# Rework of the adapter-weight (W2) stage: operands of the tile matmul exchanged, results turned on the Vector engine, and bias addition merged into a per-tile step among the LSTM weight preparation

A Trainium2 kernel in raw Bass, reviewed for correctness before it was run.

## The reference

~~~python
import numpy as np
import jax
import jax.numpy as jnp
def _softmax(x, axis=-1):
    return jax.nn.softmax(x, axis=axis)
def _gelu(x):
    return jax.nn.gelu(x, approximate=True)
def _silu(x):
    return jax.nn.silu(x)
def _sigmoid(x):
    return jax.nn.sigmoid(x)
def _layernorm(x, axis=-1, eps=1e-05):
    m = jnp.mean(x, axis=axis, keepdims=True)
    v = jnp.var(x, axis=axis, keepdims=True)
    return (x - m) / jnp.sqrt(v + eps)
def _scatter_add(tgt, idx, src, axis=0):
    return tgt.at[idx].add(src)
def _segment_sum(src, seg, n):
    return jax.ops.segment_sum(src, seg, n)
kernel_name = 'mk_cond_resid_d2_seqx_r2_6c9119'
def setup_inputs(seed: int=0):
    np.random.seed(seed)
    _w = jnp.asarray
    def _rec_inputs():
        import jax
        import jax.numpy as jnp
        _rk = jax.random.key(seed)
        x = -0.0003929 + 0.9999 * jax.random.normal(jax.random.fold_in(_rk, 1), (8, 1024, 512), jnp.float32)
        _lenS = 1024 - jax.random.randint(jax.random.fold_in(_rk, 7), (8,), 0, max(1, 1024 // 4) + 1, jnp.int32)
        _lenS2 = 1024 - jax.random.randint(jax.random.fold_in(_rk, 8), (8,), 0, max(1, 1024 // 4) + 1, jnp.int32)
        cond_1024 = 0.00386106 + 1.00199 * jax.random.normal(jax.random.fold_in(_rk, 11), (8, 512), jnp.float32)
        return (x, cond_1024)
    x, cond_1024 = _rec_inputs()
    def _L0_cond_setup():
        import jax, jax.numpy as jnp
        import numpy as np
        RANK = 8
        LN_EPS = 1e-05
        key = jax.random.key(seed)
        ks = jax.random.split(key, 8)
        B, T, D = (16, 512, 512)
        A = 512
        I = 512
        OUT = D * RANK * 4
        s = 0.02
        return {'x': jax.random.normal(ks[0], (B, T, D), jnp.float32), 'ada_emb': jax.random.normal(ks[1], (B, A), jnp.float32), 'base_up': jax.random.normal(ks[2], (D, D), jnp.float32) * s, 'base_down': jax.random.normal(ks[3], (D, D), jnp.float32) * s, 'ln_gamma': jnp.ones((A,), jnp.float32), 'ln_beta': jnp.zeros((A,), jnp.float32), 'W1': jax.random.normal(ks[4], (A, I), jnp.float32) / np.sqrt(A), 'bias1': jnp.zeros((I,), jnp.float32), 'W2': jax.random.normal(ks[5], (I, OUT), jnp.float32) / np.sqrt(I), 'bias2': jnp.zeros((OUT,), jnp.float32)}
    _L0_cond_all = _L0_cond_setup()
    _L0_cond_in = {k: v for k, v in _L0_cond_all.items() if k in ('base_up', 'base_down', 'ln_gamma', 'ln_beta', 'W1', 'bias1', 'W2', 'bias2')}
    del _L0_cond_all
    def _L1_cond_setup():
        import jax, jax.numpy as jnp
        import numpy as np
        import math
        D = 512
        H = 512
        key = jax.random.key(seed)
        k1, k2, k3, k4 = jax.random.split(key, 4)
        x = jax.random.normal(k1, (64, 256, D), dtype=jnp.float32)
        h0 = jax.random.normal(k2, (64, H), dtype=jnp.float32)
        Wx = jax.random.normal(k3, (D, 4 * H), dtype=jnp.float32) / math.sqrt(D)
        Wh = jax.random.normal(k4, (H, 4 * H), dtype=jnp.float32) / math.sqrt(H)
        b = jnp.zeros((4 * H,), dtype=jnp.float32)
        return {'x': x, 'h0': h0, 'Wx': Wx, 'Wh': Wh, 'b': b}
    _L1_cond_all = _L1_cond_setup()
    _L1_cond_in = {k: v for k, v in _L1_cond_all.items() if k in ('Wx', 'Wh', 'b')}
    del _L1_cond_all
    return {'x': x, 'cond_1024': cond_1024, 'L0_cond_base_up': _L0_cond_in['base_up'], 'L0_cond_base_down': _L0_cond_in['base_down'], 'L0_cond_ln_gamma': _L0_cond_in['ln_gamma'], 'L0_cond_ln_beta': _L0_cond_in['ln_beta'], 'L0_cond_W1': _L0_cond_in['W1'], 'L0_cond_bias1': _L0_cond_in['bias1'], 'L0_cond_W2': _L0_cond_in['W2'], 'L0_cond_bias2': _L0_cond_in['bias2'], 'L1_cond_Wx': _L1_cond_in['Wx'], 'L1_cond_Wh': _L1_cond_in['Wh'], 'L1_cond_b': _L1_cond_in['b']}
def reference(x, cond_1024, L0_cond_base_up, L0_cond_base_down, L0_cond_ln_gamma, L0_cond_ln_beta, L0_cond_W1, L0_cond_bias1, L0_cond_W2, L0_cond_bias2, L1_cond_Wx, L1_cond_Wh, L1_cond_b):
    import jax
    import jax.numpy as jnp
    def _L0_cond_ref(x, ada_emb, base_up, base_down, ln_gamma, ln_beta, W1, bias1, W2, bias2):
        import jax, jax.numpy as jnp
        import numpy as np
        RANK = 8
        LN_EPS = 1e-05
        B, T, D = x.shape
        R = RANK
        mu = jnp.mean(ada_emb, axis=-1, keepdims=True)
        var = jnp.mean(jnp.square(ada_emb - mu), axis=-1, keepdims=True)
        c = (ada_emb - mu) / jnp.sqrt(var + LN_EPS) * ln_gamma + ln_beta
        h = jax.nn.gelu(c @ W1 + bias1, approximate=False)
        w = h @ W2 + bias2
        a1, b1, a2, b2 = [t.reshape(B, D, R) for t in jnp.split(w, 4, axis=-1)]
        u = jnp.einsum('btd,bdr->btr', x, a2)
        mid = jnp.einsum('btd,dl->btl', x, base_down) + jnp.einsum('btr,blr->btl', u, b2)
        mid = jax.nn.gelu(mid, approximate=False)
        v = jnp.einsum('blr,btl->btr', b1, mid)
        out = jnp.einsum('btl,kl->btk', mid, base_up) + jnp.einsum('bkr,btr->btk', a1, v)
        return x + out
    def _L1_cond_ref(x, h0, Wx, Wh, b):
        import jax, jax.numpy as jnp
        import numpy as np
        import math
        D = 512
        H = 512
        xz = jnp.einsum('ntd,dk->ntk', x, Wx) + b
        c0 = jnp.zeros_like(h0)
        def step(carry, xz_t):
            prev_h, prev_c = carry
            z = xz_t + prev_h @ Wh
            ai, af, ao, ag = jnp.split(z, 4, axis=1)
            i = jax.nn.sigmoid(ai)
            f = jax.nn.sigmoid(af)
            o = jax.nn.sigmoid(ao)
            g = jnp.tanh(ag)
            next_c = f * prev_c + i * g
            next_h = o * jnp.tanh(next_c)
            return ((next_h, next_c), next_h)
        _, hs = jax.lax.scan(step, (h0, c0), jnp.swapaxes(xz, 0, 1))
        return jnp.swapaxes(hs, 0, 1)
    x = x + _L0_cond_ref(x, cond_1024, L0_cond_base_up, L0_cond_base_down, L0_cond_ln_gamma, L0_cond_ln_beta, L0_cond_W1, L0_cond_bias1, L0_cond_W2, L0_cond_bias2)
    x = x + _L1_cond_ref(x, cond_1024, L1_cond_Wx, L1_cond_Wh, L1_cond_b)
    return x
_drawn_inputs = setup_inputs
def setup_inputs(seed=0):
    import zlib
    import numpy as np
    out = dict(_drawn_inputs(seed))
    spreads = {'L0_cond_ln_gamma': (1.0, 0.2),
     'L0_cond_ln_beta': (0.0, 0.1),
     'L0_cond_bias1': (0.0, 0.1),
     'L0_cond_bias2': (0.0, 0.1),
     'L1_cond_b': (0.0, 0.8)}
    factors = {'L0_cond_base_up': 3.745, 'L0_cond_base_down': 3.662, 'L1_cond_Wx': 8.0, 'L1_cond_Wh': 8.0}
    for name, (base, spread) in spreads.items():
        noise = np.random.default_rng([zlib.crc32(name.encode()), seed]).standard_normal(out[name].shape)
        drawn = base * np.exp(spread * noise) if base else spread * noise
        out[name] = jnp.asarray(drawn.astype(out[name].dtype))
    for name, factor in factors.items():
        out[name] = (out[name] * factor).astype(out[name].dtype)
    return out
~~~

## The kernel before

This version passed the check below.

Parts that the change does not touch are left out, as marked.

~~~python
from contextlib import ExitStack
import concourse.bass as bass
from concourse import mybir
ALU = mybir.AluOpType
ACT = mybir.ActivationFunctionType
F32 = mybir.dt.float32
F16 = mybir.dt.float16
U32 = mybir.dt.uint32
AX_X = mybir.AxisListType.X
RMAX = bass.bass_isa.ReduceOp.max
P = 128
LN_EPS = 1e-5
H_SCALE = 2.0 ** 15
W_TOP = 2.0 ** 14
MAX_FLOOR = 2.0 ** -40
EXPONENT_BITS = 0x7F800000
def lowrank_mixer_then_lstm(nc, x, cond, base_up, base_down, ln_gamma, ln_beta, W1, bias1,
                            W2, bias2, Wx, Wh, b, out):
    NB, T, D = x.shape
    KC = D // P
    G = Wh.shape[1] // D
    R = W2.shape[1] // D // 4
    NG4 = G * D
    TB = 32
    NBLK = T // TB
    NCB = G * KC
    TOK = NB * TB
    TT = TOK // P
    BPT = NB // TT
    WT = 4 * KC
    BR = NB * R
# ... lines 32 to 38 left out
    with ExitStack() as ctx:
        def sb(name, shape, dt):
            return ctx.enter_context(nc.sbuf_tensor(name, shape, dt))
        def sem(name):
            return ctx.enter_context(nc.semaphore(name))
        banks = [ctx.enter_context(nc.psum_tensor(f"bank{i}", [P, 512], F32)) for i in range(8)]
# ... lines 45 to 50 left out
        baseu = sb("baseu", [P, KC, D], F32)
        a2_c = sb("a2_c", [P, KC, BR], F32)
        b1_c = sb("b1_c", [P, KC, BR], F32)
        b2_t = sb("b2_t", [2 * BR, D], F32)
        a1_t = sb("a1_t", [2 * BR, D], F32)
        own = sb("own", [2 * BR, NB, TB], F32)
        bias_z = sb("bias_z", [P, NCB], F32)
        h0_z = sb("h0_z", [P, NCB, NB], F32)
        w_scale = sb("w_scale", [P, 1], F32)
        w_scale_h = sb("w_scale_h", [P, 1], F32)
        gate_scale = sb("gate_scale", [P, 1], F32)
        z_units = sb("z_units", [P, 1], F32)
        arena = sb("arena", [P, 27400], F32)
        at = [0]
        def take(parts, *dims):
            n = 1
            for d in dims:
                n *= d
            v = arena[0:parts, at[0]:at[0] + n]
            at[0] += n
            if len(dims) == 1:
                return v
            names = "abcd"[:len(dims)]
            return v.rearrange(f"z ({' '.join(names)}) -> z {' '.join(names)}", **dict(zip(names[1:], dims[1:])))
        wh32 = take(P, KC, NG4)
        wx32 = wh32
        NW = 3
        w2_sb = [take(P, KC, P * R) for _ in range(NW)]
        bup, w1_sb = (w2_sb[2][:, 2 * i:2 * i + 2, :].rearrange("p a (b n) -> p (a b) n", b=2) for i in range(2))
        fac = take(P, WT, BR)
        bias_u = take(P, WT, R)
        a2_n = take(P, KC, BR)
        a1_n = take(P, KC, 2, BR)
        b2_n = take(P, KC, 2, BR)
        a2_t = take(BR, D)
        cond_sb = take(NB, D)
        cond_l = take(NB, D)
        gam = take(NB, D)
        bet = take(NB, D)
        cn = take(NB, D)
        cT = take(P, KC, NB)
        condT = take(P, KC, NB)
        b1_sb = take(P, KC)
        brow = take(NCB, P)
        wmax = take(P, 4)
        wexp = take(P, 1)
        winv = take(P, 1)
        stats = take(NB, 6)
        mv = take(NB, 2)
        veps = take(NB, 1)
        sdev = take(NB, 1)
        rstd = take(NB, 1)
        newt = take(NB, 2)
        h0_t = take(P, 2, 8, 32)
        hidT = sb("hidT", [P, KC, NB], F32)
        ld_cond = sem("ld_cond")
        ld_small = sem("ld_small")
        ld_bias = sem("ld_bias")
        ld_w1 = sem("ld_w1")
        ld_wh = sem("ld_wh")
        ld_wx = sem("ld_wx")
        ld_bup = sem("ld_bup")
        ld_bias2 = sem("ld_bias2")
        ld_w2 = [sem(f"ld_w2_{i}") for i in range(NW)]
        ad_ps = sem("ad_ps")
        ad_ok = sem("ad_ok")
        fac_ok = sem("fac_ok")
        fac_ps = sem("fac_ps")
        lane_ok = sem("lane_ok")
        ld_based = sem("ld_based")
        ident_zero = sem("ident_zero")
        ident_ok = sem("ident_ok")
        own_step = sem("own_step")
        ld_own = sem("ld_own")
        wx_ok = sem("wx_ok")
        ln_step = sem("ln_step")
        sdev_ok = sem("sdev_ok")
        cn_ok = sem("cn_ok")
        cT_ps = sem("cT_ps")
        cT_ok = sem("cT_ok")
        condT_ps = sem("condT_ps")
        condT_ok = sem("condT_ok")
        hid_ps = sem("hid_ps")
        hid_ok = sem("hid_ok")
        bup_ps = sem("bup_ps")
        bup_ok = sem("bup_ok")
        wmax_ok = sem("wmax_ok")
        wmax_all = sem("wmax_all")
# ... lines 139 to 148 left out
        with nc.Block() as block:
            @block.sync
            def _(sp):
# ... lines 152 to 158 left out
                for i in range(2):
                    sp.dma_start(w2_sb[i], w2_v[i]).then_inc(ld_w2[i], 16)
                sp.wait_ge(hid_ps, KC)
                sp.wait_ge(bup_ps, KC)
                sp.dma_start(w2_sb[2], w2_v[2]).then_inc(ld_w2[2], 16)
                for q, rows in enumerate(lanes(base_down)):
                    sp.dma_start(based[32 * q:32 * q + 32], rows).then_inc(ld_based, 16)
                with sp.Fori(1, WT // NW) as r:
                    for i in range(NW):
                        sp.wait_ge(ad_ps, r * NW + (i + 1 - NW))
                        sp.sem_inc(pace["sp"], 1)
                        sp.dma_start(w2_sb[i], w2_v[bass.ds(r * NW + i, 1)].rearrange("a p c n -> p (a c) n")
                                     ).then_inc(ld_w2[i], 16)
                sp.wait_ge(ad_ps, WT - NW)
                sp.dma_start(w2_sb[0], w2_v[WT - 1]).then_inc(ld_w2[0], 16)
                sp.wait_ge(ld_based, 16 * KC)
            @block.gpsimd
            def _(pool):
                nc.gpsimd.memset(ident[:], 0.0).then_inc(ident_zero, 1)
                pool.wait_ge(ident_zero, 1)
                nc.gpsimd.affine_select(out=ident[:], in_=ident[:], compare_op=ALU.not_equal, fill=1.0,
                                        base=0, pattern=[[-1, P]], channel_multiplier=1).then_inc(ident_ok, 1)
                nc.gpsimd.memset(own[0:BR], 1.0).then_inc(own_step, 1)
                pool.wait_ge(own_step, 1)
                nc.gpsimd.affine_select(out=own[0:BR], in_=own[0:BR], compare_op=ALU.is_ge, fill=0.0, base=0,
                                        pattern=[[-R, NB], [0, TB]], channel_multiplier=1).then_inc(own_step, 1)
                pool.wait_ge(own_step, 2)
                nc.gpsimd.affine_select(out=own[0:BR], in_=own[0:BR], compare_op=ALU.is_ge, fill=0.0, base=R - 1,
                                        pattern=[[R, NB], [0, TB]], channel_multiplier=-1).then_inc(own_step, 1)
                pool.wait_ge(own_step, 3)
                pool.dma_start(own[BR:2 * BR], own[0:BR]).then_inc(ld_own, 16)
                with nc.allow_non_contiguous_dma("512 bias values, once"):
                    pool.dma_start(b1_sb, bias1.rearrange("(c p) -> p c", p=P)).then_inc(ld_bias, 16)
                bv = b.rearrange("(g q h c p) -> h c g q p", g=G, q=KC, h=2, c=2)
                for h in range(2):
                    for c in range(2):
                        pool.dma_start(brow[8 * h + c:8 * h + c + 7:2, :].rearrange("g (q p) -> g q p", q=KC),
                                       bv[h, c]).then_inc(ld_bias, 16)
                pool.dma_start(bias_u, bias2.rearrange("(w p r) -> p w r", p=P, r=R)).then_inc(ld_bias2, 16)
                pool.wait_ge(wmax_ok, 5)
                nc.gpsimd.partition_all_reduce(wexp, winv, P, RMAX).then_inc(wmax_all, 1)
# ... lines 200 to 204 left out
                pool.wait_ge(ld_wx, 16 * KC)
                pool.wait_ge(ld_bias2, 16)
            @block.vector
            def _(dve):
                nc.vector.memset(banks[2][:], 0.0)
                nc.vector.memset(banks[3][:], 0.0).then_inc(h0_zero, 1)
                dve.wait_ge(ld_cond, 16)
                nc.vector.tensor_copy(lane_view(cond_l), in_lanes(cond_sb)).then_inc(cond_l_ok, 1)
# ... lines 213 to 215 left out
                dve.wait_ge(ln_step, 2)
                nc.vector.tensor_scalar(veps, mv[:, 1:2], LN_EPS, None, ALU.add).then_inc(ln_step, 1)
                dve.wait_ge(sdev_ok, 1)
                nc.vector.reciprocal(rstd, sdev).then_inc(ln_step, 1)
                dve.wait_ge(ln_step, 4)
                nc.vector.tensor_scalar(newt[:, 0:1], rstd, rstd, veps, ALU.mult, ALU.mult).then_inc(ln_step, 1)
                dve.wait_ge(ln_step, 5)
                nc.vector.tensor_scalar(newt[:, 1:2], newt[:, 0:1], -0.5, 1.5, ALU.mult, ALU.add).then_inc(ln_step, 1)
                dve.wait_ge(ln_step, 6)
                nc.vector.tensor_scalar(rstd, rstd, newt[:, 1:2], None, ALU.mult).then_inc(ln_step, 1)
                dve.wait_ge(ln_step, 7)
                nc.vector.tensor_scalar(cn, cond_sb, mv[:, 0:1], rstd, ALU.subtract, ALU.mult).then_inc(ln_step, 1)
                dve.wait_ge(ln_step, 8)
                dve.wait_ge(ld_small, 16 * 2)
                nc.vector.tensor_tensor(cn, cn, gam, ALU.mult).then_inc(ln_step, 1)
                dve.wait_ge(ln_step, 9)
                nc.vector.tensor_tensor(cn, cn, bet, ALU.add).then_inc(cn_ok, 1)
                dve.wait_ge(condT_ps, 1)
                nc.vector.tensor_copy(condT, banks[1][:, 0:KC * NB].rearrange("p (c n) -> p c n", c=KC)).then_inc(condT_ok, 1)
                dve.wait_ge(cT_ps, 1)
                nc.vector.tensor_copy(cT, banks[0][:, 0:KC * NB].rearrange("p (c n) -> p c n", c=KC)).then_inc(cT_ok, 1)
                for lc in range(KC):
                    dve.wait_ge(bup_ps, lc + 1)
                    nc.vector.tensor_scalar(lane_view(baseu[:, lc, :]), in_lanes(banks[4 + lc][:]), H_SCALE, None,
                                            ALU.mult).then_inc(bup_ok, 1)
                dve.wait_ge(ld_wh, 16 * KC)
                for kb in range(KC):
                    nc.vector.tensor_reduce(wmax[:, kb:kb + 1], wh32[:, kb, :], AX_X, ALU.max,
                                            apply_absolute_value=True).then_inc(wmax_ok, 1)
                dve.wait_ge(wmax_ok, 4)
                nc.vector.tensor_reduce(winv, wmax, AX_X, ALU.max).then_inc(wmax_ok, 1)
                dve.wait_ge(wmax_all, 1)
                nc.vector.tensor_scalar(wexp, wexp, MAX_FLOOR, None, ALU.max).then_inc(ws_step, 1)
                dve.wait_ge(ws_step, 1)
                nc.vector.tensor_scalar(wexp.bitcast(U32), wexp.bitcast(U32), EXPONENT_BITS, None,
                                        ALU.bitwise_and).then_inc(ws_step, 1)
                dve.wait_ge(ws_step, 2)
                nc.vector.reciprocal(winv, wexp).then_inc(ws_step, 1)
                dve.wait_ge(ws_step, 3)
                nc.vector.tensor_scalar(w_scale[:], winv, W_TOP, None, ALU.mult).then_inc(ws_step, 1)
                nc.vector.tensor_scalar(w_scale_h[:], winv, 0.5 * W_TOP, None, ALU.mult).then_inc(ws_step, 1)
                nc.vector.tensor_scalar(z_units[:], winv, W_TOP * H_SCALE, None, ALU.mult).then_inc(ws_step, 1)
                nc.vector.tensor_scalar(gate_scale[:], wexp, 1.0 / (W_TOP * H_SCALE), None, ALU.mult).then_inc(ws_step, 1)
                dve.wait_ge(ws_step, 7)
                for kb in range(KC):
                    for lo, hi, sc in ((0, 3 * D, w_scale_h), (3 * D, 4 * D, w_scale)):
                        nc.vector.tensor_scalar(wh_hi[:, kb, lo:hi], wh32[:, kb, lo:hi], sc[:, 0:1], None,
                                                ALU.mult).then_inc(whi_ok, 1)
                for kb in range(KC):
                    dve.wait_ge(whi_ok, 2 * kb + 2)
                    for lo, hi, sc in ((0, 3 * D, w_scale_h), (3 * D, 4 * D, w_scale)):
                        nc.vector.scalar_tensor_tensor(out=wh_lo[:, kb, lo:hi], in0=wh32[:, kb, lo:hi], scalar=sc[:, 0:1],
                                                       in1=wh_hi[:, kb, lo:hi], op0=ALU.mult,
                                                       op1=ALU.subtract).then_inc(wlo_ok, 1)
                nc.vector.tensor_scalar(bias_z[:], banks[1][:, 64:64 + NCB], z_units[:, 0:1], None,
                                        ALU.mult).then_inc(bz_ok, 1)
                dve.wait_ge(bz_ok, 1)
                for half in range(2):
                    nc.vector.tensor_scalar(bias_z[:, 8 * half:8 * half + 6], bias_z[:, 8 * half:8 * half + 6], 0.5, None,
                                            ALU.mult).then_inc(bz_ok, 1)
                dve.wait_ge(h0_ps, 1)
                for half in range(2):
                    nc.vector.transpose(h0_t[:, half].rearrange("p a b -> p (a b)"), banks[2 + half][:, 0:256]).then_inc(h0_tr, 1)
                dve.wait_ge(h0_tr, 2)
                for half in range(2):
                    nc.vector.tensor_scalar(h0_z[:, 8 * half:8 * half + 6, :], h0_t[:, half, 0:6, 0:NB], z_units[:, 0:1], 0.5,
                                            ALU.mult, ALU.mult).then_inc(h0_ok, 1)
                    nc.vector.tensor_scalar(h0_z[:, 8 * half + 6:8 * half + 8, :], h0_t[:, half, 6:8, 0:NB],
                                            z_units[:, 0:1], None, ALU.mult).then_inc(h0_ok, 1)
                dve.wait_ge(ld_wx, 16 * KC)
                for kb in range(KC):
                    for g in range(G):
                        for half in range(2):
                            cb = 8 * half + 2 * g
                            src = wx32[:, kb, g * D:(g + 1) * D].rearrange("p (q h c l) -> p h c q l", q=KC, h=2, c=2)
                            nc.vector.tensor_scalar(wx_l[:, kb, cb:cb + 2, :].rearrange("p c (q l) -> p c q l", q=KC),
                                                    src[:, half], 0.5 if g < 3 else 1.0, None, ALU.mult).then_inc(wx_ok, 1)
                def add_bias(j, dst):
                    dve.wait_ge(ad_ok, KC * (j + 1))
                    nc.vector.tensor_tensor(dst.rearrange("p q (b r) -> p q b r", r=R),
                                            fac[:, KC * j:KC * (j + 1), :].rearrange("p q (b r) -> p q b r", r=R),
                                            bias_u[:, KC * j:KC * (j + 1), :].unsqueeze(2).to_broadcast([P, KC, NB, R]),
                                            ALU.add).then_inc(fac_ok, 1)
                dve.wait_ge(ld_bias2, 16)
                for i in range(2):
                    add_bias(0, a1_n[:, :, i, :])
                add_bias(1, b1_c[:])
                add_bias(2, a2_n)
                for i in range(2):
                    add_bias(3, b2_n[:, :, i, :])
                dve.wait_ge(fac_ps, 1)
                nc.vector.tensor_scalar(lane_view(a1_t[:]), in_lanes(banks[3][:]), H_SCALE, None, ALU.mult)
                dve.wait_ge(fac_ps, 2)
                nc.vector.tensor_copy(lane_view(a2_t), in_lanes(banks[0][0:BR, :])).then_inc(lane_ok, 1)
                dve.wait_ge(fac_ps, 3)
                nc.vector.tensor_copy(b2_t[:], banks[2][:])
                dve.wait_ge(fac_ps, 4)
                nc.vector.tensor_copy(a2_c[:], banks[1][:, 0:KC * BR].rearrange("p (k r) -> p k r", k=KC)).then_inc(lane_ok, 1)
            @block.scalar
            def _(act):
                act.wait_ge(ln_step, 3)
                nc.scalar.activation(sdev, veps, ACT.Sqrt).then_inc(sdev_ok, 1)
                act.wait_ge(ld_bias, 16 * 5)
                for i in range(KC):
                    act.wait_ge(hid_ps, i + 1)
                    nc.scalar.activation(hidT[:, i, :], banks[0][:, 64 + i * NB:64 + (i + 1) * NB], ACT.Gelu,
                                         bias=b1_sb[:, i:i + 1]).then_inc(hid_ok, 1)
                def take_tile(w, i):
                    act.wait_ge(ad_ps, w + 1)
                    nc.scalar.activation(fac[:, bass.ds(w, 1), :].rearrange("p a n -> p (a n)"), banks[4 + i][:, 0:BR],
                                         ACT.Copy).then_inc(ad_ok, 1)
                with act.Fori(0, WT // NW) as r:
                    for i in range(NW):
                        take_tile(r * NW + i, i)
                take_tile(WT - 1, 0)
            @block.tensor
            def _(pe):
                pe.wait_ge(ident_ok, 1)
                pe.wait_ge(cond_l_ok, 1)
                for B in range(KC):
                    mm = nc.tensor.transpose(banks[1][:, B * NB:(B + 1) * NB], cond_l[:, B * P:(B + 1) * P], ident[0:NB, 0:NB])
                pe.wait_ge(ld_bias, 16 * 5)
                nc.tensor.transpose(banks[1][:, 64:64 + NCB], brow, ident[0:NCB, 0:NCB]).then_inc(condT_ps, 1)
                pe.wait_ge(ld_bup, 16)
                for lc in range(KC):
                    for kc in range(KC):
                        mm = nc.tensor.transpose(banks[4 + lc][:, kc * P:(kc + 1) * P], bup[:, kc, lc * P:(lc + 1) * P],
                                                 ident[:])
                    mm.then_inc(bup_ps, 1)
                pe.wait_ge(cn_ok, 1)
                for c in range(KC):
                    mm = nc.tensor.transpose(banks[0][:, c * NB:(c + 1) * NB], cn[:, c * P:(c + 1) * P], ident[0:NB, 0:NB])
                mm.then_inc(cT_ps, 1)
                pe.wait_ge(cT_ok, 1)
                pe.wait_ge(ld_w1, 16)
                for i in range(KC):
                    if i:
                        pe.wait_ge(hid_ok, i)
                    for c in range(KC):
                        mm = nc.tensor.matmul(banks[0][:, 64 + i * NB:64 + (i + 1) * NB], w1_sb[:, c, i * P:(i + 1) * P], cT[:, c, :],
                                              start=(c == 0), stop=(c == KC - 1))
                    mm.then_inc(hid_ps, 1)
                pe.wait_ge(condT_ok, 1)
                pe.wait_ge(ld_wh, 16 * KC)
                pe.wait_ge(h0_zero, 1)
                for half in range(2):
                    for kb in range(KC):
                        for q in range(KC):
                            mm = nc.tensor.matmul(
                                banks[2 + half][32 * q:32 * q + NB, 0:256], condT[:, kb, :],
                                wh32[:, kb, :].rearrange("p (g q c) -> p g q c", g=G, q=KC)[:, :, q, 64 * half:64 * half + 64],
                                start=(kb == 0), stop=(kb == KC - 1), tile_position=(0, 32 * q))
                mm.then_inc(h0_ps, 1)
                def tile(w, turn, i):
                    pe.wait_ge(ld_w2[i], turn * 16 + 16)
                    if isinstance(turn, int) and turn == 0:
                        pe.wait_ge(bup_ok, i + 1)
                    else:
                        pe.wait_ge(ad_ok, w + (1 - NW))
                    for r in range(R):
                        for c in range(KC):
                            mm = nc.tensor.matmul(banks[4 + i][:, 0:BR].rearrange("p (b r) -> p b r", r=R)[:, :, r],
                                                  w2_sb[i][:, c, :].rearrange("p (u r) -> p u r", r=R)[:, :, r],
                                                  hidT[:, c, :], start=(c == 0), stop=(c == KC - 1))
                    mm.then_inc(ad_ps, 1)
                pe.wait_ge(hid_ok, KC)
                for i in range(NW):
                    tile(i, 0, i)
                with pe.Fori(1, WT // NW) as turn:
                    for i in range(NW):
                        tile(turn * NW + i, turn, i)
                tile(WT - 1, WT // NW, 0)
                pe.wait_ge(bz_ok, 1)
                pe.wait_ge(h0_tr, 2)
                pe.wait_ge(fac_ok, 2)
                for k in range(KC):
                    mm = nc.tensor.transpose(banks[3][:, k * P:(k + 1) * P], a1_n[:, k].rearrange("p a b -> p (a b)"), ident[:])
                mm.then_inc(fac_ps, 1)
                pe.wait_ge(fac_ok, 4)
                for k in range(KC):
                    mm = nc.tensor.transpose(banks[0][0:BR, k * P:(k + 1) * P], a2_n[:, k], ident[:])
                mm.then_inc(fac_ps, 1)
                pe.wait_ge(fac_ok, 6)
                for k in range(KC):
                    mm = nc.tensor.transpose(banks[2][:, k * P:(k + 1) * P], b2_n[:, k].rearrange("p a b -> p (a b)"), ident[:])
                mm.then_inc(fac_ps, 1)
                pe.wait_ge(lane_ok, 1)
                for k in range(KC):
                    mm = nc.tensor.transpose(banks[1][:, k * BR:(k + 1) * BR], a2_t[:, k * P:(k + 1) * P], ident[0:BR, 0:BR])
                mm.then_inc(fac_ps, 1)
        at[0] = 0
        XS = 4
        xz = take(P, NCB, NB, 2 * TB)
        x2s = take(P, XS * KC, TOK)
        hs = take(P, KC, NB, 2 * TB)
        xn = take(P, TT, D)
        xl = take(P, TT, D)
        xT = take(P, KC, TOK)
        midT = take(P, KC, TOK)
        um = take(2 * BR, NB, TB)
        vm = take(2 * BR, NB, TB)
        y_t = take(P, P)
        y_n = [take(P, D) for _ in range(TT)]
        h_st = sb("h_st", [P, 2, KC, 2 * NB], F16)
# ... lines 420 to 463 left out
        st_y = sem("st_y")
        z_bank = banks[0:2]
        proj_bank = banks[2:4]
        mix_bank = banks[4:7]
        y_bank = banks[7]
        wh_v = [w[:].rearrange("p k (g q c) -> p k g q c", g=G, q=KC) for w in (wh_hi, wh_lo)]
        x_v = x.rearrange("b (m t) d -> m b t d", t=TB)
# ... lines 471 to 475 left out
        UM_AT, MID_AT, VM_AT, OUT_AT, MIX_END = 3, 4, 17, 18, 31
        TERMS = KC + 1
        def terms(base, s):
            return [i for i in range(TERMS * KC) if base + 2 * i // 3 == s]
        def last_step(base, k):
            return base + 2 * (TERMS * k + TERMS - 1) // 3
        with nc.Block() as block:
            @block.sync
            def _(sp):
                def load_x(m):
                    for bt in range(NB):
                        sp.dma_start(xn[TB * (bt % BPT):TB * (bt % BPT + 1), bt // BPT, :],
                                     x_v[bass.ds(m & (NBLK - 1), 1), bt].rearrange("m t d -> (m t) d")).then_inc(ld_xn, 16)
                def store_y(n, tt):
                    sp.wait_ge(y_ok, n * (TT * KC) + (tt * KC + KC + 1))
                    sp.sem_inc(pace["sp"], 1)
                    for i in range(BPT):
                        sp.dma_start(out_v[bass.ds((n + NBLK - 1) & (NBLK - 1), 1), tt * BPT + i].rearrange(
                            "m t d -> (m t) d"), y_n[tt][TB * i:TB * (i + 1), :]).then_inc(st_y, 16)
                    sp.wait_ge(st_y, n * (16 * NB) + 16 * BPT * (tt + 1))
# ... lines 496 to 500 left out
                for tt in range(TT):
                    sp.sem_inc(y_free[tt], 1)
                with sp.Fori(0, NBLK) as n:
                    store_y(n, 0)
                    sp.wait_ge(xl_ok, n * TT + TT * 4)
# ... lines 506 to 513 left out
            def _(pool):
# ... lines 515 to 521 left out
                def y_sum(n, k):
# ... lines 523 to 526 left out
                    nc.gpsimd.tensor_tensor(
                        y_t.rearrange("p (b t) -> p b t", t=TB),
                        hs_t[:, B * NB + tt * BPT:B * NB + (tt + 1) * BPT, bass.ds(((n + 1) & 1) * TB, TB)],
                        x2s_t[:, bass.ds(((n + 3) & (XS - 1)) * (KC * NB) + (B * NB + tt * BPT), BPT), :],
                        ALU.add).then_inc(y_add, 1)
                def keep_h(s, pos, t):
                    pool.wait_ge(h32_ok[0], t + 1)
                    pool.wait_ge(h32_ok[1], t + 1)
                    pool.sem_inc(pace["pool"], 1)
                    nc.gpsimd.tensor_copy(hs[:, :, :, bass.ds(pos, 1)].rearrange("p c b t -> p c (b t)"),
                                          hc[:, s & 1]).then_inc(hs_ok, 1)
                for m in range(3):
# ... lines 539 to 541 left out
                pool.sem_inc(hs_ok, 2)
                with pool.Fori(0, NBLK) as n:
                    for s in range(TB):
                        if s % KC == 0:
# ... lines 546 to 552 left out
            def _(pe):
                def mix(m, s):
                    if s < 2:
                        for B in (2 * s, 2 * s + 1):
# ... lines 557 to 563 left out
                            for tt in range(TT):
                                mm = nc.tensor.transpose(mix_out(B)[:, tt * P:(tt + 1) * P],
                                                         xl[:, tt, B * P:(B + 1) * P], ident[:])
                            mm.then_inc(xT_ps, 1)
                    if s == UM_AT:
                        pe.wait_ge(xT_ok, m * KC + KC)
                        for B in range(KC):
                            part = slice(BR * (B % 2), BR * (B % 2) + BR)
                            mm = nc.tensor.matmul(mix_out(4)[part, 0:TOK], a2_c[:, B, :], xT[:, B, :],
                                                  start=(B < 2), stop=(B >= 2), tile_position=(0, BR * (B % 2)))
                        mm.then_inc(um_ps, 1)
                    for i in terms(MID_AT, s):
                        lc, term = i // TERMS, i % TERMS
# ... lines 577 to 589 left out
                    if s == VM_AT:
                        pe.wait_ge(mid_ok, m * KC + KC)
                        for lc in range(KC):
                            part = slice(BR * (lc % 2), BR * (lc % 2) + BR)
                            mm = nc.tensor.matmul(mix_out(9)[part, 0:TOK], b1_c[:, lc, :], midT[:, lc, :],
                                                  start=(lc < 2), stop=(lc >= 2), tile_position=(0, BR * (lc % 2)))
                        mm.then_inc(vm_ps, 1)
                    for i in terms(OUT_AT, s):
                        B, term = i // TERMS, i % TERMS
# ... lines 599 to 611 left out
                def project(m, s):
# ... lines 613 to 617 left out
                    for i in range(2):
# ... lines 619 to 622 left out
                        if kb == KC - 1:
                            mm.then_inc(proj_ps, 1)
                def turn_y(n, k):
                    pe.wait_ge(y_add, n * (TT * KC) + (k + 1))
                    pe.wait_ge(y_ok, n * (TT * KC) + (k + 1))
                    nc.tensor.transpose(y_bank[:, 0:P], y_t, ident[:]).then_inc(y_ps, 1)
                def recur(parity, n_half, chunks, start=False, stop=False):
                    for kb in chunks:
# ... lines 631 to 662 left out
            @block.scalar
            def _(act):
                gate_s = act.alloc_register("gate_s")
                proj_s = act.alloc_register("proj_s")
                act.reg_load(gate_s, gate_scale[0:1, 0:1].bitcast(U32))
                act.reg_load(proj_s, w_scale[0:1, 0:1].bitcast(U32))
                def mix(m, s):
                    for B in (2 * s, 2 * s + 1) if s < 2 else ():
                        act.wait_ge(xT_ps, m * KC + (B + 1))
                        nc.scalar.activation(xT[:, B, :], mix_out(B)[:, 0:TOK], ACT.Copy).then_inc(xT_ok, 1)
                    for lc in range(KC):
                        if s == last_step(MID_AT, lc):
                            act.wait_ge(mid_ps, m * KC + (lc + 1))
                            nc.scalar.activation(midT[:, lc, :], mix_out(5 + lc)[:, 0:TOK], ACT.Gelu).then_inc(mid_ok, 1)
                def take_projection(m, turn):
                    for i in range(2):
                        cb = 2 * turn + i
                        act.wait_ge(proj_ps, m * NCB + (cb + 1))
                        nc.scalar.activation(xz[:, cb, :, bass.ds((m & 1) * TB, TB)],
                                             proj_bank[i][:, 0:TOK].rearrange("p (b t) -> p b t", t=TB), ACT.Identity,
                                             bias=bias_z[:, cb:cb + 1], scale=proj_s).then_inc(proj_ok, 1)
                def xz_step(pos):
                    nc.scalar.activation(xc[:], xz[:, :, :, bass.ds(pos, 1)].rearrange("p a b t -> p a (b t)"),
                                         ACT.Copy).then_inc(xc_ok, 1)
                def take_y(n, k):
                    tt, B = k // KC, k % KC
                    act.wait_ge(y_ps, n * (TT * KC) + (k + 2))
                    if B == 0:
                        act.wait_ge(y_free[tt], n + 1)
                    nc.scalar.activation(y_n[tt].rearrange("a (q B p) -> a B q p", q=KC, B=KC)[:, B],
                                         y_bank[:, 0:P].rearrange("a (q p) -> a q p", q=KC), ACT.Copy,
# ... lines 694 to 701 left out
                with act.Fori(0, NBLK) as n:
                    for s in range(TB):
# ... lines 704 to 706 left out
                        else:
                            act.wait_ge(h0_in, 1)
                            xz_step((n & 1) * TB)
                        mix(n + 2, s)
# ... lines 711 to 714 left out
                        for half in range(2):
                            act.wait_ge(z_ok[half], t + 1)
                            nc.scalar.activation(gt[half][:, 0:8, :], z[half][:], ACT.Tanh, scale=gate_s).then_inc(gt_ok[half], 1)
                            act.wait_ge(gt_ok[half], t + 1)
                            nc.scalar.activation(os_[half][:], gt[half][:, 4:6, :], ACT.Copy, bias=0.5 * H_SCALE,
                                                 scale=0.5 * H_SCALE)
                            act.wait_ge(cell_ok[half], t + 1)
                            nc.scalar.activation(tc[half][:], cell2[half], ACT.Tanh, scale=0.5).then_inc(tc_ok[half], 1)
                for k in range(TT * KC):
                    take_y(NBLK, k)
            @block.vector
            def _(dve):
                def mix(m, s):
# ... lines 728 to 735 left out
                    for B in range(KC):
                        if s == last_step(OUT_AT, B):
                            dve.wait_ge(out_ps, m * KC + (B + 1))
                            nc.vector.scalar_tensor_tensor(
                                out=x2s[:, bass.ds((m & (XS - 1)) * KC + B, 1), :].rearrange("p a t -> p (a t)"),
                                in0=xT[:, B, :], scalar=2.0 * H_SCALE, in1=mix_out(10 + B)[:, 0:TOK], op0=ALU.mult,
                                op1=ALU.add).then_inc(x2_ok, 1)
                def to_lanes(half, t):
                    dve.wait_ge(z_ps[half], t + 1)
                    nc.vector.transpose(zt[half][:].rearrange("p a b -> p (a b)"),
                                        z_bank[half][:, 0:256]).then_inc(zt_ok[half], 1)
                def add_projection(half, t):
                    dve.wait_ge(zt_ok[half], t + 1)
                    nc.vector.tensor_tensor(u[half][:], zt[half][:, :, 0:NB],
                                            xc[:, 8 * half:8 * half + 8, :], ALU.add).then_inc(u_ok[half], 1)
                def add_low(half, t):
                    dve.wait_ge(u_ok[half], t + 1)
                    nc.vector.tensor_tensor(z[half][:], zt[half][:, :, NB:2 * NB], u[half][:],
                                            ALU.add).then_inc(z_ok[half], 1)
                def cell_parts(half, t):
                    dve.wait_ge(gt_ok[half], t + 1)
# ... lines 757 to 759 left out
                def new_cell(half, t):
                    dve.wait_ge(parts_ok[half], t + 1)
                    nc.vector.scalar_tensor_tensor(out=cell2[half], in0=parts[half][:, 2:4, :], scalar=0.5,
                                                   in1=parts[half][:, 0:2, :], op0=ALU.mult,
                                                   op1=ALU.add).then_inc(cell_ok[half], 1)
                def new_h(half, par, t):
                    ch = slice(2 * half, 2 * half + 2)
# ... lines 767 to 788 left out
                dve.wait_ge(proj_ok, NCB)
                nc.vector.tensor_tensor(xz[:, :, :, 0], xz[:, :, :, 0], h0_z[:], ALU.add).then_inc(h0_in, 1)
                with dve.Fori(0, NBLK) as n:
                    for s in range(TB):
# ... lines 793 to 811 left out
_INS = ['x', 'cond_1024', 'L0_cond_base_up', 'L0_cond_base_down', 'L0_cond_ln_gamma', 'L0_cond_ln_beta',
        'L0_cond_W1', 'L0_cond_bias1', 'L0_cond_W2', 'L0_cond_bias2', 'L1_cond_Wx', 'L1_cond_Wh', 'L1_cond_b']
_OUTS = [((8, 1024, 512), 'float32')]
def kernel(**inputs):
# ... lines 816 to 821 left out
    for name in _INS:
        a = _np.ascontiguousarray(inputs[name])
        arrays[f"in_{name}_dram"] = a
        args.append(nc.dram_tensor(f"in_{name}_dram", a.shape, _mybir.dt.from_np(a.dtype), kind="ExternalInput").ap())
    for i, (shape, dtype) in enumerate(_OUTS):
        dt = _mybir.dt.from_np(_np.dtype(dtype))
        args.append(nc.dram_tensor(f"out_{i}_dram", shape, dt, kind="ExternalOutput").ap())
# ... lines 829 to 833 left out
~~~

## The change

The stage that builds the low-rank factors from `hidT` and W2 used 32 narrow matmuls per tile with W2 as the stationary operand. The change makes `hidT` the stationary operand and streams 256 W2 columns per matmul into four column tiles, so a tile costs 16 matmuls. The Vector engine then turns each bank with one 32×32 block transpose into `ft` and adds `bias_u` directly into `a1_n`, `b1_c`, `a2_n` or `b2_n`. These per-tile steps are spread among the Wh split and the Wx scaling, and the Scalar engine's copy loop and the `fac` buffer disappear.

~~~diff
--- before.py
+++ after.py
@@ -76,10 +76,10 @@
         wx32 = wh32
         NW = 3
         w2_sb = [take(P, KC, P * R) for _ in range(NW)]
         bup, w1_sb = (w2_sb[2][:, 2 * i:2 * i + 2, :].rearrange("p a (b n) -> p (a b) n", b=2) for i in range(2))
-        fac = take(P, WT, BR)
         bias_u = take(P, WT, R)
+        ft = take(P, R, 32)
         a2_n = take(P, KC, BR)
         a1_n = take(P, KC, 2, BR)
         b2_n = take(P, KC, 2, BR)
         a2_t = take(BR, D)
@@ -112,9 +112,10 @@
         ld_bup = sem("ld_bup")
         ld_bias2 = sem("ld_bias2")
         ld_w2 = [sem(f"ld_w2_{i}") for i in range(NW)]
         ad_ps = sem("ad_ps")
-        ad_ok = sem("ad_ok")
+        ad_zero = sem("ad_zero")
+        ad_tr = sem("ad_tr")
         fac_ok = sem("fac_ok")
         fac_ps = sem("fac_ps")
         lane_ok = sem("lane_ok")
         ld_based = sem("ld_based")
@@ -237,8 +238,20 @@
                 for lc in range(KC):
                     dve.wait_ge(bup_ps, lc + 1)
                     nc.vector.tensor_scalar(lane_view(baseu[:, lc, :]), in_lanes(banks[4 + lc][:]), H_SCALE, None,
                                             ALU.mult).then_inc(bup_ok, 1)
+                dve.wait_ge(bup_ok, NW)
+                for i in range(NW):
+                    nc.vector.memset(banks[4 + i][:], 0.0).then_inc(ad_zero, 1)
+                def take_tile(w):
+                    j, q = w // KC, w % KC
+                    dve.wait_ge(ad_ps, w + 1)
+                    nc.vector.transpose(ft.rearrange("p a b -> p (a b)"), banks[4 + w % NW][:, 0:32 * R]).then_inc(ad_tr, 1)
+                    dve.wait_ge(ad_tr, w + 1)
+                    for dst in ((a1_n[:, q, 0], a1_n[:, q, 1]), (b1_c[:, q],), (a2_n[:, q],), (b2_n[:, q, 0], b2_n[:, q, 1]))[j]:
+                        nc.vector.tensor_tensor(dst.rearrange("p (b r) -> p r b", r=R), ft[:, :, 0:NB],
+                                                bias_u[:, w, :].unsqueeze(2).to_broadcast([P, R, NB]),
+                                                ALU.add).then_inc(fac_ok, 1)
                 dve.wait_ge(ld_wh, 16 * KC)
                 for kb in range(KC):
                     nc.vector.tensor_reduce(wmax[:, kb:kb + 1], wh32[:, kb, :], AX_X, ALU.max,
                                             apply_absolute_value=True).then_inc(wmax_ok, 1)
@@ -256,18 +269,19 @@
                 nc.vector.tensor_scalar(w_scale_h[:], winv, 0.5 * W_TOP, None, ALU.mult).then_inc(ws_step, 1)
                 nc.vector.tensor_scalar(z_units[:], winv, W_TOP * H_SCALE, None, ALU.mult).then_inc(ws_step, 1)
                 nc.vector.tensor_scalar(gate_scale[:], wexp, 1.0 / (W_TOP * H_SCALE), None, ALU.mult).then_inc(ws_step, 1)
                 dve.wait_ge(ws_step, 7)
+                dve.wait_ge(ld_bias2, 16)
                 for kb in range(KC):
                     for lo, hi, sc in ((0, 3 * D, w_scale_h), (3 * D, 4 * D, w_scale)):
                         nc.vector.tensor_scalar(wh_hi[:, kb, lo:hi], wh32[:, kb, lo:hi], sc[:, 0:1], None,
                                                 ALU.mult).then_inc(whi_ok, 1)
-                for kb in range(KC):
                     dve.wait_ge(whi_ok, 2 * kb + 2)
                     for lo, hi, sc in ((0, 3 * D, w_scale_h), (3 * D, 4 * D, w_scale)):
                         nc.vector.scalar_tensor_tensor(out=wh_lo[:, kb, lo:hi], in0=wh32[:, kb, lo:hi], scalar=sc[:, 0:1],
                                                        in1=wh_hi[:, kb, lo:hi], op0=ALU.mult,
                                                        op1=ALU.subtract).then_inc(wlo_ok, 1)
+                    take_tile(kb)
                 nc.vector.tensor_scalar(bias_z[:], banks[1][:, 64:64 + NCB], z_units[:, 0:1], None,
                                         ALU.mult).then_inc(bz_ok, 1)
                 dve.wait_ge(bz_ok, 1)
                 for half in range(2):
@@ -281,29 +295,21 @@
                     nc.vector.tensor_scalar(h0_z[:, 8 * half:8 * half + 6, :], h0_t[:, half, 0:6, 0:NB], z_units[:, 0:1], 0.5,
                                             ALU.mult, ALU.mult).then_inc(h0_ok, 1)
                     nc.vector.tensor_scalar(h0_z[:, 8 * half + 6:8 * half + 8, :], h0_t[:, half, 6:8, 0:NB],
                                             z_units[:, 0:1], None, ALU.mult).then_inc(h0_ok, 1)
+                for w in range(KC, 2 * KC):
+                    take_tile(w)
                 dve.wait_ge(ld_wx, 16 * KC)
                 for kb in range(KC):
+                    take_tile(2 * KC + kb)
                     for g in range(G):
                         for half in range(2):
                             cb = 8 * half + 2 * g
                             src = wx32[:, kb, g * D:(g + 1) * D].rearrange("p (q h c l) -> p h c q l", q=KC, h=2, c=2)
                             nc.vector.tensor_scalar(wx_l[:, kb, cb:cb + 2, :].rearrange("p c (q l) -> p c q l", q=KC),
                                                     src[:, half], 0.5 if g < 3 else 1.0, None, ALU.mult).then_inc(wx_ok, 1)
-                def add_bias(j, dst):
-                    dve.wait_ge(ad_ok, KC * (j + 1))
-                    nc.vector.tensor_tensor(dst.rearrange("p q (b r) -> p q b r", r=R),
-                                            fac[:, KC * j:KC * (j + 1), :].rearrange("p q (b r) -> p q b r", r=R),
-                                            bias_u[:, KC * j:KC * (j + 1), :].unsqueeze(2).to_broadcast([P, KC, NB, R]),
-                                            ALU.add).then_inc(fac_ok, 1)
-                dve.wait_ge(ld_bias2, 16)
-                for i in range(2):
-                    add_bias(0, a1_n[:, :, i, :])
-                add_bias(1, b1_c[:])
-                add_bias(2, a2_n)
-                for i in range(2):
-                    add_bias(3, b2_n[:, :, i, :])
+                for w in range(3 * KC, WT):
+                    take_tile(w)
                 dve.wait_ge(fac_ps, 1)
                 nc.vector.tensor_scalar(lane_view(a1_t[:]), in_lanes(banks[3][:]), H_SCALE, None, ALU.mult)
                 dve.wait_ge(fac_ps, 2)
                 nc.vector.tensor_copy(lane_view(a2_t), in_lanes(banks[0][0:BR, :])).then_inc(lane_ok, 1)
@@ -319,16 +325,8 @@
                 for i in range(KC):
                     act.wait_ge(hid_ps, i + 1)
                     nc.scalar.activation(hidT[:, i, :], banks[0][:, 64 + i * NB:64 + (i + 1) * NB], ACT.Gelu,
                                          bias=b1_sb[:, i:i + 1]).then_inc(hid_ok, 1)
-                def take_tile(w, i):
-                    act.wait_ge(ad_ps, w + 1)
-                    nc.scalar.activation(fac[:, bass.ds(w, 1), :].rearrange("p a n -> p (a n)"), banks[4 + i][:, 0:BR],
-                                         ACT.Copy).then_inc(ad_ok, 1)
-                with act.Fori(0, WT // NW) as r:
-                    for i in range(NW):
-                        take_tile(r * NW + i, i)
-                take_tile(WT - 1, 0)
             @block.tensor
             def _(pe):
                 pe.wait_ge(ident_ok, 1)
                 pe.wait_ge(cond_l_ok, 1)
@@ -368,16 +366,16 @@
                 mm.then_inc(h0_ps, 1)
                 def tile(w, turn, i):
                     pe.wait_ge(ld_w2[i], turn * 16 + 16)
                     if isinstance(turn, int) and turn == 0:
-                        pe.wait_ge(bup_ok, i + 1)
+                        pe.wait_ge(ad_zero, i + 1)
                     else:
-                        pe.wait_ge(ad_ok, w + (1 - NW))
-                    for r in range(R):
-                        for c in range(KC):
-                            mm = nc.tensor.matmul(banks[4 + i][:, 0:BR].rearrange("p (b r) -> p b r", r=R)[:, :, r],
-                                                  w2_sb[i][:, c, :].rearrange("p (u r) -> p u r", r=R)[:, :, r],
-                                                  hidT[:, c, :], start=(c == 0), stop=(c == KC - 1))
+                        pe.wait_ge(ad_tr, w + (1 - NW))
+                    for c in range(KC):
+                        for k in range(KC):
+                            mm = nc.tensor.matmul(banks[4 + i][32 * k:32 * k + NB, 0:32 * R], hidT[:, c, :],
+                                                  w2_sb[i][:, c, 32 * R * k:32 * R * (k + 1)].rearrange("p (u r) -> p r u", r=R),
+                                                  start=(c == 0), stop=(c == KC - 1), tile_position=(0, 32 * k))
                     mm.then_inc(ad_ps, 1)
                 pe.wait_ge(hid_ok, KC)
                 for i in range(NW):
                     tile(i, 0, i)
@@ -386,17 +384,17 @@
                         tile(turn * NW + i, turn, i)
                 tile(WT - 1, WT // NW, 0)
                 pe.wait_ge(bz_ok, 1)
                 pe.wait_ge(h0_tr, 2)
-                pe.wait_ge(fac_ok, 2)
+                pe.wait_ge(fac_ok, 2 * KC)
                 for k in range(KC):
                     mm = nc.tensor.transpose(banks[3][:, k * P:(k + 1) * P], a1_n[:, k].rearrange("p a b -> p (a b)"), ident[:])
                 mm.then_inc(fac_ps, 1)
-                pe.wait_ge(fac_ok, 4)
+                pe.wait_ge(fac_ok, 4 * KC)
                 for k in range(KC):
                     mm = nc.tensor.transpose(banks[0][0:BR, k * P:(k + 1) * P], a2_n[:, k], ident[:])
                 mm.then_inc(fac_ps, 1)
-                pe.wait_ge(fac_ok, 6)
+                pe.wait_ge(fac_ok, 6 * KC)
                 for k in range(KC):
                     mm = nc.tensor.transpose(banks[2][:, k * P:(k + 1) * P], b2_n[:, k].rearrange("p a b -> p (a b)"), ident[:])
                 mm.then_inc(fac_ps, 1)
                 pe.wait_ge(lane_ok, 1)
~~~

## The check

The check is the build for the chip, then a run in the instruction-level simulator with its race detector on. The run must end, and the outputs must be finite and agree with the reference within bounds. The ways it can end:

A. it passes
B. a data race: two accesses to the same memory (SBUF, PSUM or DRAM) that nothing orders, a PSUM bank conflict among them
C. a semaphore race: a wait that different increments can meet, or an increment or clear that is not ordered with a wait and can change what the wait sees
D. deadlock or hang: instructions wait on each other for ever, whether the build finds the cycle, the simulator stops, or the run times out
E. NaN or inf turns up in an output or on the way
F. wrong values: finite, but they differ from the reference by more than the check allows
G. a read of memory that was never written or still holds another tile's data, or an access out of bounds
H. the build refuses the kernel: no space, an operand or instruction that the hardware rules do not allow, or a check of the builder such as low-precision accumulation
I. the chip stops the program with an error

## The review, before the run

Sizes: NB=8, KC=4, R=8, BR=64, WT=16, NW=3.

**Layout.** Column block k of a tile holds W2 columns (32k+u)·8+r. The view `"p (u r) -> p r u"` puts them at r·32+u, in partitions 32k+b. The 32×32 block transpose yields `ft[32k+u, r, b]`. `ft[:, :, 0:NB]`, `dst.rearrange("p (b r) -> p r b")` and `bias_u[:, w, :].unsqueeze(2)` all run as (r, b), so each element gets its own bias. Tile w = 4j+q goes to factor j, chunk q, as before. Safe.

**Accumulation.** `start=(c == 0)` is issued once per k, and each k writes its own 32-partition quadrant. The PSUM page of the Trainium skill says `first_mm` clears bits per bank and written quadrant, so the four open groups do not disturb each other. The unchanged h0 matmuls use the same form: an 8-column stationary operand, N=256, `tile_position=(0, 32 * q)` and a three-dimensional moving operand.

**Unwritten PSUM.** The transpose reads all 128 partitions, but the matmuls write only 8 rows per quadrant. `nc.vector.memset(banks[4 + i][:], 0.0)` fills the rest once, and no later tile writes those rows.

**Banks 4 to 6.** The `baseu` reads precede the memset through `dve.wait_ge(bup_ok, NW)`. The first tiles wait `ad_zero` ≥ i+1. Tile w ≥ 3 waits `ad_tr` ≥ w-2, which is the transpose of tile w-3 out of the same bank. Tile 15 uses bank 4 and waits 13. The transpose waits `ad_ps` ≥ w+1. No bank is shared by two engines without an order.

**W2 buffers.** SP still frees them by `ad_ps`. `ld_w2[0]` receives six loads, 96, and tile 15 waits 5·16+16 = 96.

**fac_ok.** Two increments for each of tiles 0 to 3 give 8. One for each of tiles 4 to 11 gives 12, then 16. Two for each of tiles 12 to 15 give 24. The PE waits are 8, 16 and 24, which match. `b1_c` is read only in the next block.

**Wh split.** `whi_ok` reaches 2kb+2 before that wait in the fused loop. A `wlo_ok` count still implies that both passes over that kb have read `wh32`, so a Wx load gated on the counts remains safe. The load lines are not shown.

**Deadlock.** `take_tile(0)` needs PE past the hidden layer, h0 and `ad_zero`, and Vector has served all of these earlier. `take_tile(3)` needs SP's reload after `ad_ps` ≥ 1 and `ad_tr` ≥ 1, both already given. The h0 matmuls precede all tiles on PE, so `h0_ps` arrives. `ld_wx` depends on the Wh split, whose interleaved tiles need no Wx. Nothing on PE before tile 15 waits for `fac_ok`. There is no cycle.

**bias_u** is waited for (`ld_bias2`) before the first tile. The arena use shrinks. Accumulation stays fp32 over the same four chunks, so numerics hardly move.

**Least trusted place: `ft`, a single buffer.** The read after the transpose is covered by `dve.wait_ge(ad_tr, w + 1)`, which also orders the successive writes of `ft`. The next transpose, however, overwrites `ft` with no wait on the `fac_ok` of the preceding adds.

For tiles 0 to 3 the `whi_ok` waits close this, and for 3 to 4 the `bz_ok` and `h0_tr` waits do. For 4→5→6→7, from tile 7 to 8 and onward, only Vector's queue order stands between the reads and the overwrite; `ad_ps` ≥ w+1 carries back only `ad_tr` ≥ w-2.

This is a write after a read on one strictly FIFO engine. The later instruction cannot write before the earlier one has streamed its inputs. The hazard documented on the Vector page of the Trainium skill is read after write. A detector that demands a semaphore here too would report a data race. The explicit `bup_ok` wait before the memsets shows the author guarding a similar case, so the doubt stays open.

Chances: A 64%, B 24%, C 2%, D 3%, E 1%, F 2%, G 2%, H 2%, I 0%.

Forecast: A

## The result

The version failed with a data race.

~~~text
RaceCondition: Single-core race (core 0)
WRITE(arena) without proper synchronization with prior op READ(arena) which is DVE instruction #73, but this WRITE is only synchronized with DVE instructions through #72.
Prior Instruction I-259 : DVE TensorTensor wait:S[ad_tr]>=5 out=[dt.float32@b1_c_set:[[256, 128], [1, 8], [8, 8]]] in=[dt.float32@arena_set+20608:[[27400, 128], [32, 8], [1, 8]], dt.float32@arena_set+20512:[[27400, 128], [1, 8], [0, 8]]] op=AluOpType.add  update:S[fac_ok]++1
Current Instruction I-261 : DVE StreamTranspose wait:S[ad_ps]>=6 out=[dt.float32@arena_set+20608:[[27400, 128], [1, 256]]] in=[dt.float32@bank6_set:[[512, 128], [1, 256]]]  update:S[ad_tr]++1
~~~

## The repair

A later version passed the same check. Against the failing version:

~~~diff
--- before.py
+++ after.py
@@ -238,18 +238,20 @@
                 for lc in range(KC):
                     dve.wait_ge(bup_ps, lc + 1)
                     nc.vector.tensor_scalar(lane_view(baseu[:, lc, :]), in_lanes(banks[4 + lc][:]), H_SCALE, None,
                                             ALU.mult).then_inc(bup_ok, 1)
                 dve.wait_ge(bup_ok, NW)
                 for i in range(NW):
                     nc.vector.memset(banks[4 + i][:], 0.0).then_inc(ad_zero, 1)
                 def take_tile(w):
                     j, q = w // KC, w % KC
+                    if w > 0:
+                        dve.wait_ge(fac_ok, w + min(w, KC) + max(w - 3 * KC, 0))
                     dve.wait_ge(ad_ps, w + 1)
                     nc.vector.transpose(ft.rearrange("p a b -> p (a b)"), banks[4 + w % NW][:, 0:32 * R]).then_inc(ad_tr, 1)
                     dve.wait_ge(ad_tr, w + 1)
                     for dst in ((a1_n[:, q, 0], a1_n[:, q, 1]), (b1_c[:, q],), (a2_n[:, q],), (b2_n[:, q, 0], b2_n[:, q, 1]))[j]:
                         nc.vector.tensor_tensor(dst.rearrange("p (b r) -> p r b", r=R), ft[:, :, 0:NB],
                                                 bias_u[:, w, :].unsqueeze(2).to_broadcast([P, R, NB]),
                                                 ALU.add).then_inc(fac_ok, 1)
                 dve.wait_ge(ld_wh, 16 * KC)
                 for kb in range(KC):
~~~

## Why

The fault is in `take_tile`, around the single buffer `ft`. Each call transposes a PSUM bank into `ft` and then reads `ft` in one or two adds:

`nc.vector.transpose(ft.rearrange("p a b -> p (a b)"), banks[4 + w % NW][:, 0:32 * R]).then_inc(ad_tr, 1)`

The transpose waits only through `dve.wait_ge(ad_ps, w + 1)`, which says that the matmuls of tile w are done. It says nothing about the adds of tile w-1, which read `ft`. Those adds raise `fac_ok`, and in the failing version no Vector line waits on `fac_ok`.

The message can be tied to tiles by counting. The prior instruction waits `ad_tr` ≥ 5, and `dve.wait_ge(ad_tr, w + 1)` makes that w = 4. Its bias input sits at arena offset 20512. `wh32` (8192) and three W2 buffers (12288) put `bias_u` at 20480, so 20512 is `bias_u[:, 4, :]`. `ft` follows 128 elements later at 20608, the address in both instructions. The current instruction waits `ad_ps` ≥ 6, so w = 5, and 4 + 5 % 3 gives bank 6, as printed.

The add is #73, and the overwrite is synchronized only through #72. That fits the transpose of tile 4 being #72, seen complete by the `ad_tr` ≥ 5 wait; the number is not printed, so this is an inference. The path through PE carries less: tile 5 on PE waits `pe.wait_ge(ad_tr, w + (1 - NW))`, that is `ad_tr` ≥ 3.

The earlier handovers pass because other waits happen to cover them. After the adds of tiles 0, 1 and 2, the next trip issues `wh_hi` instructions and waits `dve.wait_ge(whi_ok, 2 * kb + 2)`, which covers every earlier Vector instruction. After tile 3 come the waits on `bz_ok` and `h0_tr`. From tile 4, `for w in range(KC, 2 * KC)` calls `take_tile` back to back with no such wait.

By the same reading, every handover from 4→5 to 14→15 is open, eleven in all. The Wx scalings raise `wx_ok`, but the Vector code of this block never waits on it. PE waits on `fac_ok` only after tile 15. The tool reported only the first of these.

The version before gave each tile its own slot in `fac`, so nothing there was overwritten. Replacing `fac` with one `ft` created the hazard.

The repair adds, before the `ad_ps` wait:

`dve.wait_ge(fac_ok, w + min(w, KC) + max(w - 3 * KC, 0))`

The expression is the exact number of adds in tiles 0 to w-1. For w = 4 it gives 8, for w = 5 it gives 9, for w = 12 it gives 16 and for w = 15 it gives 22. Two adds per tile in the first and last four tiles, and one in the middle eight, give the same sums. Only these adds raise `fac_ok`, so the count is met only when all earlier readers of `ft` have finished.

It cannot deadlock, since the awaited adds stand earlier in the same queue. `if w > 0:` skips the tile with no earlier reader. For w = 1 to 4 the wait is redundant beside the existing ones.

This is a real ordering between reader and overwriter, not a change that hides the access from the detector. Nothing else differs, and the repaired version passed, so the remaining parts of the rework meet the check. Alternating two `ft` buffers could also ease the reuse; not run.

The evidence does not settle whether the unordered overwrite changed any value; the run stopped at the race.

## On a chip

Harm on a chip is not shown and seems unlikely: both instructions run on the Vector engine, whose queue the Trainium skill's TensorE page calls strict FIFO, and the skill's VectorE page measures stale data only for a read after a write. That same VectorE page says a next instruction that is not held starts early and measures no write-after-read case between two instructions, so neither safety nor damage is established.

## The review in hindsight

The review found the exact place and chose another letter. It named `ft` as least trusted, said the next transpose "overwrites `ft` with no wait on the `fac_ok` of the preceding adds", and even gave the first open handover, 4→5. It then gave B 24% and forecast A.

The step that carried the forecast, which the result does not show to be false of the engine, is: "The later instruction cannot write before the earlier one has streamed its inputs." That argues about how the engine behaves. The check includes a race detector, which asks whether a wait orders the two accesses; the review named that possibility but leaned, without support, towards queue order on one engine being enough for it.

The code pointed the other way. The same change puts `dve.wait_ge(bup_ok, NW)` before the memsets, where Vector's own reads of the banks precede Vector's own writes. That is the same kind of pair as the adds and the next transpose of `ft`. The review quoted this line and still left the doubt open, although it had shown that no wait covered the handovers from tile 4 on. The rest of its counts, on `fac_ok`, `ad_tr`, the banks and `ld_w2`, is borne out by the repaired version passing.

## What to carry to other kernels

When a change replaces one slot per iteration with a single scratch buffer, list every reader of the old contents and find the wait that proves each one done before the next write, even when reader and writer share an engine. In this run the detector did not take queue order on the Vector engine as that proof.

Check each handover separately: waits meant for other data covered the first four here, and the race began where the calls came back to back. When the number of readers varies by iteration, check that the awaited count is their exact cumulative count and that nothing else raises that semaphore.
